# A change to a kernel

A Trainium2 kernel in raw Bass. Each change is traced through the code before it is run; then its result is given, and at the end why.

## The inputs

From the reference program:

~~~python
kernel_name = 'mk_adaln_ffn_d2_seqx_r4_fa6ca3'
~~~

The reference program's inputs, by name, type and shape:

~~~text
x: float32 [4, 512, 512]
cond_2048: float32 [4, 512]
L0_cond_W_ih: float32 [512, 1536]
L0_cond_W_hh: float32 [512, 1536]
L0_cond_b_ih: float32 [1536]
L0_cond_b_hh: float32 [1536]
L0_ffn_weight: float32 [512, 512]
L0_ffn_lora_A: float32 [8, 16, 512]
L0_ffn_lora_B: float32 [8, 512, 16]
L0_ffn_router_w: float32 [8, 512]
L1_ffn_gate_w: float32 [8, 512]
L1_ffn_gate_b: float32 [8]
L1_ffn_w1: float32 [8, 1024, 512]
L1_ffn_b1: float32 [8, 1024]
L1_ffn_w2: float32 [8, 512, 512]
L1_ffn_b2: float32 [8, 512]
~~~

## The kernel

This version passes the check below. Parts that the changes do not touch are left out, as marked.

~~~python
import numpy as np
import concourse.bass as bass
from concourse import mybir
from contextlib import ExitStack
F32 = mybir.dt.float32
F16 = mybir.dt.float16
I32 = mybir.dt.int32
U32 = mybir.dt.uint32
AX = mybir.AxisListType.X
ACT = mybir.ActivationFunctionType
ALU = mybir.AluOpType
B, T, D = 4, 512, 512
P = 128
K = D // P
TB = 64
NB = T // TB
N = B * TB
G3 = 3 * K
E = 8
RANK = 16
HALF = (K * 2 * D + K * D) // 2
UPW = K * 2 * D
PER = 5
# ... lines 24 to 30 stand in the diff
FB = T // FT
FN = B * FT
NT = (2 * FN + E * (P - 1)) // P
SLOT = 6
HEAD = 29
TAIL = 9
EVEN, ODD = (NT + 1) // 2, NT // 2
assert NT == 15 and HEAD + NT * SLOT + TAIL == FT
# ... lines 39 to 101 left out
    v, at, n = (1 + s // FIRST, s % FIRST, FIRST) if s < TB else (5 + (s - TB) // LATER, (s - TB) % LATER, LATER)
# ... lines 103 to 107 left out
def adaln_ffn_kernel(nc, x, h0, grid, w_ih, w_hh, b_ih, b_hh, w_base, lora_a, lora_b, w_router,
                     w_gate, b_gate, w_moe, b1, b2, ident, sel_all, iota_e, iota_f, out):
    scratch = nc.dram_tensor("moe_split", (2 * E, P, 2, HALF), F16).ap()
    gates_in = nc.dram_tensor("gates_in", (NB, P, GIB), F32).ap()
    up_rows = nc.dram_tensor("up_rows", (2, 2 * K * E, P), F16).ap()
    x_rows = nc.dram_tensor("x_rows", (NT * P, 2 * D), F16).ap()
    y_rows = nc.dram_tensor("y_rows", (NT * P, D), F32).ap()
    ctx = ExitStack()
    with ctx:
        def sb(name, shape, dt):
            return ctx.enter_context(nc.sbuf_tensor(name, shape, dt))
# ... lines 119 to 122 left out
        whh = sb("whh", [P, 2, K, 3 * D], F16)
        wih = sb("wih", [P, 2, K, 3 * D], F16)
        wm = sb("wm", [P, 2, 2, 2, HALF], F16)
        wbase = sb("wbase", [P, 2, K, D], F16)
        wlr = sb("wlr", [P, 2, K, RW], F16)
        wlb = sb("wlb", [P, 2, D], F16)
        wgs = sb("wgs", [P, 2, K, E], F16)
        gm = sb("gm", [P, 2, B, K, D], F16)
        gi = sb("gi", [P, 2, G3, B, TB], F32)
        hxs = sb("hxs", [P, 2, 2, K, B, FT], F16)
        xr = sb("xr", [P, K, B, FT], F32)
        x1 = sb("x1", [P, K, B, FT], F32)
        x1s = sb("x1s", [P, 2, K, B, FT], F16)
        brow = sb("brow", [P, 2, 2 * D], F16)
        b2w = sb("b2w", [RANKS, D], F16)
        mix = sb("mix", [P, B, RANKS], F16)
        mixt = sb("mixt", [RANKS, B, P], F16)
        bg = sb("bg", [P, E], F32)
        idt = sb("idt", [P, P], F32)
        id16 = sb("id16", [P, P], F16)
        tri = sb("tri", [P, P], F16)
        ones = sb("ones", [P, P], F16)
        ones_as = sb("ones_as", [P, P], F16)
        iote = sb("iote", [P, E], F32)
        iott = sb("iott", [P, 2 * E], F32)
        iotf = sb("iotf", [P, 2 * K], F32)
        bi = sb("bi", [P, G3], F32)
        bh = sb("bh", [P, G3], F32)
        b1s = sb("b1s", [P, E, 2, K], F32)
        hh = sb("hh", [P, K * B, 2], F32)
# ... lines 153 to 158 stand in the diff
        na = sb("na", [P, K * B, GROUP], F32)
        omz = sb("omz", [P, K * B, 2], F32)
        seq_h = sb("seq_h", [P, K * B, 2], F32)
        lg = sb("lg", [P, B, E], F32)
        top = sb("top", [P, B, E], F32)
        tix = sb("tix", [P, B, E], U32)
        tif = sb("tif", [P, B, 2], F32)
        tdf = sb("tdf", [P, B, 2], F32)
# ... lines 167 to 170 left out
        both = sb("both", [P, B, E], F16)
# ... lines 172 to 188 left out
        gws = sb("gws", [P, 2, B, K, E], F16)
        neg16 = sb("neg16", [P, P], F16)
# ... lines 191 to 196 left out
        ring_w = [wm[:, 0], wm[:, 1],
                  whh[:, :, :, :].rearrange("p w k n -> p (w k n)").rearrange("p (a b n) -> p a b n", a=2, b=2),
                  gi[:, :, :, :, :].rearrange("p a m b t -> p (a m b t)").bitcast(F16).rearrange(
                      "p (a b n) -> p a b n", a=2, b=2)]
        spare_rows = hxs[:, FB % 2].rearrange("p a k b t -> p (a k b t)")
        ring_b = [brow[:, 0], brow[:, 1], spare_rows[:, 0:2 * D], spare_rows[:, 2 * D:4 * D]]
        h_in = na[:, :, :].rearrange("p a o -> p (a o)")[:, 0:K * B]
        x1_f = x1[:, :, :, :].rearrange("p k b t -> p (k b t)")
        xr_f = xr[:, :, :, :].rearrange("p k b t -> p (k b t)")
        x1s_f = x1s[:, :, :, :, :].rearrange("p a k b t -> p (a k b t)")
        x1s_f32 = x1s_f.bitcast(F32)
        wih_f = wih[:, :, :, :].rearrange("p w k n -> p (w k n)")
        xs = [hxs[:, 1].rearrange("p a k b t -> p (a k b t)")[:, i * 2 * K * N:(i + 1) * 2 * K * N].rearrange(
            "p (a k n) -> p a k n", a=2, k=K) for i in range(2)]
        xv = xr_f[:, 0:K * N].rearrange("p (k n) -> p k n", k=K)
        stage_l0 = xr_f[:, K * N:2 * K * N]
        gmt = [v.bitcast(F16).rearrange("p (a k n) -> p a k n", a=2, k=K) for v in
# ... lines 214 to 219 stand in the diff
        b2_rows = brow[0:E, 1, 0:2 * D].rearrange("p (a n) -> p a n", a=2)
        zeros = gm[:, 0, B - 1, 0:2].rearrange("p k n -> p (k n)")
        def unit(i, n=1):
            return wih_f[:, i * 2 * D:(i + n) * 2 * D]
        xg = [unit(i) for i in range(2)]
        xgt, yt = (unit(i).rearrange("p (a k n) -> p a k n", a=2, k=K) for i in (2, 6))
        sig = unit(3).bitcast(F32)
# ... lines 227 to 233 left out
        bank_g = [pb(f"bank_g{i}") for i in range(2)]
        bank = [pb(f"bank{i}") for i in range(4)]
        bank_l = [pb(f"bank_l{i}") for i in range(2)]
        half_l = [bk[:, :].bitcast(F16).rearrange("p (a k n) -> p a k n", a=2, k=K) for bk in bank_l]
        bank_glu, bank_lin, bank_down = bank[0:3]
        bank_xt = bank[3][:, :].bitcast(F16).rearrange("p (a k n) -> p a k n", a=2, k=K)
        bank_yt = half_l[0]
        p_low = [bk[:, 0:2 * RW].rearrange("p (b c) -> p b c", c=RW) for bk in bank_l]
        p_log, p_rank = (bank_l[1][:, i * B * E:(i + 1) * B * E].rearrange("p (b e) -> p b e", e=E) for i in range(2))
        p_count = bank_l[1][:, 2 * B * E:(2 * B + 1) * E]
        p_gw = bank_l[1][:, 2 * P:2 * P + B * K * E].rearrange("p (b k e) -> p b k e", b=B, k=K)
        h = hh[:, :, 1:2].rearrange("p (k b) o -> p k (b o)", b=B)
        hs_cols, early_cols = (v[:, :, :].rearrange("p g i -> p (g i)") for v in (hs, hs_early))
        hs_new = hs[:, :, :].rearrange("p g i -> p i g")[:, 4:6]
        hs_hi, hs_lo = hs_new[:, 0], hs_new[:, 1]
        early_scan = early_cols.rearrange("p (c s) -> p s c", s=4)[:, 0]
        early_hi = hs_early[:, :, 4]
# ... lines 251 to 257 stand in the diff
                 (("r", rz[:, 0:K * B]), ("seq_n", seq_n), ("na", na), ("omz", omz), ("seq_h", seq_h), ("hh", hh))}
# ... lines 259 to 265 stand in the diff
            sample_mm x2_hi x2_sub x2_lo gate_mm pick_done rank_mm slots_done eid_done hot_done scattered
            xt_mm xt_out up_mm sig_done lin_done y_done y_hi y_lo yt_mm yt_out down_mm d_out
            scaled combined back_mm final_done out_stored
        """.split()
        S = {n: sem(n) for n in names}
        stage_in = [sem("stage_in_a"), sem("stage_in_b")]
        stored = [sem("stored_a"), sem("stored_b")]
        gi_stored = [sem("gi_stored_a"), sem("gi_stored_b")]
# ... lines 274 to 288 left out
        def up_at(at):
            return slice(at % HALF, at % HALF + D)
# ... lines 291 to 293 left out
            return f * (ODD if par else EVEN) + h
        @block.sync
        def _(sp):
            for q in range(3):
                sp.dma_start(part_of(wm32[0], q), part_of(w_ih, q)).then_inc(wih_in[q], 16)
                if q == 0:
                    sp.dma_start(xv, x[0]).then_inc(S["x_in"], 16)
                    for dst, src in ((bi[:, :], b_ih), (bh[:, :], b_hh), (h_in, h0.rearrange("p k b -> p (k b)")),
# ... lines 302 to 311 stand in the diff
            def load_half(n):
                sp.dma_start(wm32[0][:, n % 2 * HALF:(n % 2 + 1) * HALF], w_moe[n]).then_inc(stage_in[n % 2], 16)
            def load_l0(q):
                if q:
                    sp.wait_ge(S["l0_split"], q)
                if q < 2:
                    sp.dma_start(stage_l0, w_base[:, q * 2 * D:(q + 1) * 2 * D]).then_inc(S["l0_in"], 16)
                if q == 2:
# ... lines 320 to 324 left out
            def gi_half(v, q):
                sp.wait_ge(S["gi_done"], v * G3 + (q + 1) * (G3 // 2))
                at = 1 if v < 5 else 0
                m = slice(q * G3 // 2, (q + 1) * G3 // 2)
# ... lines 329 to 331 left out
            sp.dma_start(g_in, grid[0:1].to_broadcast([P, D])).then_inc(S["grid_in"], 16)
# ... lines 333 to 336 left out
            for s in range(FT):
                if s in PUT:
                    sp.wait_ge(S["h_ready"], s + 1)
# ... lines 340 to 343 left out
                if s in GRID_LOAD:
                    b = GRID_LOAD[s]
                    sp.wait_ge(S["grid_chain"], (b - 1) * GRID_CHAIN + 1)
                    sp.dma_start(g_in, grid[b:b + 1].to_broadcast([P, D])).then_inc(S["grid_in"], 16)
# ... lines 348 to 374 left out
            def expert_of(f, j):
                if j < E:
                    return slice(j, j + 1)
# ... lines 378 to 429 left out
            for f in range(FB - 1):
                g = f + 1
                sp.wait_ge(S["h_ready"], g * FT + 1)
# ... lines 433 to 436 left out
                for j in range(2):
                    sp.wait_ge(S["h_ready"], g * FT + 5 + 5 * j)
# ... lines 439 to 443 left out
                for j in range(NT):
# ... lines 445 to 451 left out
                    if j == 6 and g + 1 < FB:
                        sp.wait_ge(S["h_ready"], g * FT + TB + 1)
# ... lines 454 to 456 left out
            sp.wait_ge(S["h_ready"], FB * FT + 1)
# ... lines 458 to 478 left out
        def _(pe):
            mm = nc.tensor.matmul
            def gru(t):
                pe.wait_ge(S["h_hi"], t + 1)
                for k in range(K):
                    for j in range(K):
                        at = j * 3 * P
                        mm(bank_g[0][32 * j:32 * j + 32, 0:2 * P], early_cols[:, 8 * B * k:8 * B * (k + 1)],
                           whh[:, 1, k, at:at + 2 * P], start=(k == 0), stop=False)
                pe.wait_ge(S["h_ready"], t + 1)
                for k in range(K):
                    for j in range(K):
                        at = j * 3 * P
# ... lines 492 to 504 stand in the diff
                if j == 0 and v * G3 + m >= len(bank):
                    pe.wait_ge(S["gi_done"], v * G3 + (m + 1 - len(bank)))
                i = mm(bank[m % len(bank)][:, 0:N], wih[:, w, k, m * P:(m + 1) * P],
                       xs[v % 2][:, a, k],
                       start=(j == 0), stop=(j == len(GI) - 1))
                if j == len(GI) - 1:
                    i.then_inc(S["gi_mm"], 1)
            def low(f, half):
                for c in range(2):
                    for j, (k, w, a) in enumerate(LOW):
                        i = mm(p_low[half][:, c], hxs[:, f % 2, a, k, half * 2 + c], wlr[:, w, k],
                               start=(j == 0), stop=(j == len(LOW) - 1))
                i.then_inc(S["low_mm"], 1)
            def base(f, lo, hi):
                for o, k, w, a in BASE[lo:hi]:
                    mm(bank[o][:, :], wbase[:, w, k, o * P:(o + 1) * P],
                       hxs[:, f % 2, a, k].rearrange("p b t -> p (b t)"),
                       start=(k == 0 and w == 0 and a == 0), stop=False, skip_group_check=True)
            def lora(f, o):
                for w, a in PARTS:
                    i = mm(bank[o][:, :], wlb[:, w, o * P:(o + 1) * P], axs[:, a],
                           start=False, stop=(a == 1), skip_group_check=True)
                i.then_inc(S["l0_mm"], 1)
            def sample(f, lo, hi):
                for b, k, w, a in SAMPLE[lo:hi]:
                    if (b, w, a) == (0, 0, 0):
                        pe.wait_ge(S["x1_lo"], f * K + k + 1)
                    i = mm(bank[b][:, :], x1s[:, a, k, b], gm[:, w, b, k],
# ... lines 533 to 535 left out
            def sub_hi(f, b):
                pe.wait_ge(S["x2_hi"], f * B + b + 1)
                mm(bank[b][:, :], neg16[:, :], x2s[b][:, 0], start=False, stop=True, skip_group_check=True
                   ).then_inc(S["x2_sub"], 1)
            def gate(f, b):
                if b == 0:
                    pe.wait_ge(S["x1_lo"], (f + 1) * K)
                for j, (k, w, a) in enumerate(LOW):
                    i = mm(p_log[:, b], x1s[:, a, k, b], gws[:, w, b, k], start=(j == 0), stop=(j == len(LOW) - 1))
                i.then_inc(S["gate_mm"], 1)
            def rank(f):
                pe.wait_ge(S["pick_done"], f + 1)
                for b in range(B):
                    for c in range(b + 1):
                        mm(p_rank[:, b], (tri if c == b else ones)[:, :], both[:, c], start=(c == 0), stop=(c == b))
                for c in range(B):
                    i = mm(p_count, ones[:, :], both[:, c], start=(c == 0), stop=(c == B - 1))
                i.then_inc(S["rank_mm"], 1)
            def head(s, f):
                if s == 0:
                    pe.wait_ge(S["h_kept"], (f + 1) * FT + 1)
# ... lines 557 to 564 left out
                if s == 5:
                    pe.wait_ge(S["axw_done"], f * 2 + 2)
                    for b in range(B):
                        i = nc.tensor.transpose(bank_l[0][:, b * P:(b + 1) * P], axw[:, b].rearrange("p e r -> p (e r)"),
                                                idt[:, :])
# ... lines 570 to 597 left out
            def pick_rows(f, j):
                pe.wait_ge(S["x2_lo"], (f + 1) * B)
                pe.wait_ge(S["hot_done"], j + 1)
                for a in range(2):
                    for k in range(K):
                        for b in range(B):
                            i = mm(bank_g[a][:, k * P:(k + 1) * P], x2s[b][:, a, k * P:(k + 1) * P], hot[:, j, b],
                                   start=(b == 0), stop=(b == B - 1))
                i.then_inc(S["xt_mm"], 1)
            def keep_busy(f, s):
                if s == min(IDLE):
                    pe.wait_ge(S["slots_done"], f + 1)
                for _ in range(IDLE.get(s, 0)):
                    mm(bank_l[1][:, :], id16[:, :], gm[:, 0, 0, 0], start=True, stop=True, skip_group_check=True)
# ... lines 612 to 620 left out
            def up(f, h, par, u):
# ... lines 622 to 626 left out
                for n in range(*UP_CUT[u]):
# ... lines 628 to 630 left out
                    if k is None:
                        mm(bk[:, :], ones_as[0:2, :], ring_b[j % ring(f)][0:2, half * D:(half + 1) * D],
                           start=False, stop=True).then_inc(S["up_mm"], 1)
                    else:
                        at = k * 2 * D + half * D
                        mm(bk[:, :], xgt[:, a, k], weights(f, j)[:, at // HALF, w, up_at(at)], start=(c == 0), stop=False)
# ... lines 637 to 642 left out
            def down(f, h, par, u):
# ... lines 644 to 648 left out
                for n in range(*DOWN_CUT[u]):
                    k, w, a = DOWN[n]
                    i = mm(bank_down[:, :], yt[:, a, k], weights(f, j)[:, 1, w, up_at(UPW + k * D)],
# ... lines 652 to 668 left out
            def last_down(f, i):
                if i < 2:
                    down(f, NT // 2, 0, 3 + i)
                if i >= 5:
# ... lines 673 to 675 left out
                    for k in range(K):
                        nc.tensor.transpose(bank[b][:, k * P:(k + 1) * P], got[b][0][:, k * P:(k + 1) * P], idt[:, :])
                        r = mm(bank[b][:, k * P:(k + 1) * P], b2w[:, k * P:(k + 1) * P], mixt[:, b],
                               start=False, stop=True, skip_group_check=True)
                    r.then_inc(S["back_mm"], 1)
            def blk(g, gru_on):
                f = g - 1
                def step(s):
                    if gru_on:
                        gru(g * FT + s)
                for s in range(HEAD):
                    step(s)
# ... lines 688 to 690 left out
                for u in range(SLOT):
                    step(HEAD + u)
                    slot(f, 0, 0, u, first=True)
                for it in range(ODD - 1):
                    for par in (1, 0):
                        for u in range(SLOT):
                            step(it * 2 * SLOT + (HEAD + SLOT + (1 - par) * SLOT + u))
                            slot(f, it + (1 - par), par, u)
                for j in (NT - 2, NT - 1):
                    for u in range(SLOT):
                        step(HEAD + j * SLOT + u)
                        slot(f, j // 2, j % 2, u, more=j + 1 < NT)
                for i in range(TAIL):
                    step(HEAD + NT * SLOT + i)
# ... lines 705 to 707 left out
            def turn_grid(b, j):
# ... lines 709 to 711 left out
                for a in range(2):
                    for k in range(K):
                        i = nc.tensor.transpose(half_l[0][:, a, k], gm[:, a, b, k, j * P:(j + 1) * P], id16[:, :])
                i.then_inc(S["gmt_mm"], 1)
            def gate_grid(b, k):
                pe.wait_ge(S["gmt_out"], (b + 1) * K)
                pe.wait_ge(S["l0_split"], 4)
                for n, (j, w, a) in enumerate(LOW):
                    i = mm(p_gw[:, b, k], gmt[j][:, a, k], wgs[:, w, j], start=(n == 0), stop=(n == len(LOW) - 1))
                i.then_inc(S["gw_mm"], 1)
            pe.wait_ge(S["x_split"], 1)
            for m in range(G3):
                if m % K == 0:
# ... lines 725 to 730 stand in the diff
                v, at, n = visit(s)
                if v is not None:
                    if at == 0 or (v, at) == (1, 2):
                        pe.wait_ge(S["x_split"], v + 1) if GIS[v][at] else None
                    for m, j in GIS[v][at]:
                        gi_piece(v, m, j)
                if s in TURN_AT:
# ... lines 738 to 740 left out
                if s == B1_AT:
                    nc.tensor.transpose(bank_l[1][0:2 * K * E, 0:P], b1s[:, :, :, :].rearrange("p e g k -> p (e g k)"), idt[:, :]
# ... lines 743 to 751 left out
        def _(act):
            def run(dst, src, func, **kw):
                return nc.scalar.activation(dst, src, func, **kw)
            def gates_now(t, col):
                act.wait_ge(S["n_pre"], t)
                now = gi[:, col // TB, :, :, col % TB:col % TB + 1]
                run(ext.unsqueeze(3), now[:, 0:2 * K], ACT.Copy)
                run(seq_n[:, :, GROUP - 1:GROUP].rearrange("p (k b) o -> p k b o", b=B), now[:, 2 * K:], ACT.Copy
                    ).then_inc(S["now_in"], 1)
            def gru_rz(t):
                act.wait_ge(S["rz_pre"], t + 1)
                run(r_new.rearrange("p a o -> p (a o)"), pre[:, :, :].rearrange("p m b -> p (m b)"),
                    ACT.Sigmoid, scale=1 / PS).then_inc(S["rz_done"], 1)
            def gru_n(t):
                act.wait_ge(S["n_pre"], t + 1)
                run(seq_h[:, :, 0:1], n_new, ACT.Tanh, scale=1 / PS).then_inc(S["n_done"], 1)
# ... lines 768 to 772 left out
            def gi_out(v, m):
# ... lines 774 to 776 left out
                run(gi[:, 1 if 0 < v < 5 else 0, m], bank[m % len(bank)][:, 0:N].rearrange("p (b t) -> p b t", b=B),
                    ACT.Identity, bias=bi[:, m:m + 1]).then_inc(S["gi_done"], 1)
            def x_hi(v):
# ... lines 780 to 782 left out
                run(xs[v % 2][:, 0], xv, ACT.Copy, scale=AS).then_inc(S["x_hi"], 1)
            def moe_hi(c):
# ... lines 785 to 790 left out
                run(wm[:, 1, q % 2, 0, lo:hi], wm32[0][:, q % 2 * HALF + lo:q % 2 * HALF + hi],
                    ACT.Copy, scale=WS).then_inc(S["moe_hi"], 1)
            def grid_abs(b, k):
                act.wait_ge(S["grid_chain"], b * GRID_CHAIN + 2)
                run(g_a, g_t, ACT.Abs, scale=-1.0, bias=iotf[:, k:k + 1]).then_inc(S["grid_a"], 1)
            def grid_hat(b, k):
# ... lines 797 to 801 left out
                run(g_r, g_a, ACT.Relu, scale=-WS, bias=ws_col[:, 0:1]).then_inc(S["grid_r"], 1)
                act.wait_ge(S["grid_r"], i + 1)
                run(gm[:, 0, b, k], g_r, ACT.Copy).then_inc(S["grid_hi"], 1)
            def grid_out(b, j):
# ... lines 806 to 808 left out
                run(gmt[j], half_l[0], ACT.Copy).then_inc(S["gmt_out"], 1)
            def l0_hi(q):
                act.wait_ge(S["l0_in"], (16, 32, 64, 96)[q])
                if q < 2:
                    run(wbase[:, 0, 2 * q:2 * q + 2].rearrange("p k n -> p (k n)"), stage_l0, ACT.Copy, scale=WS
                        ).then_inc(S["l0_hi"], 1)
                if q == 2:
                    run(wlr[:, 0, :, 0:P], stage_l0[:, 0:D].rearrange("p (k n) -> p k n", k=K), ACT.Copy, scale=WS)
                    run(wlb[:, 0], stage_l0[:, D:2 * D], ACT.Copy, scale=WS).then_inc(S["l0_hi"], 1)
                if q == 3:
                    run(wlr[:, 0, :, P:], stage_l0[:, 0:K * E].rearrange("p (k n) -> p k n", k=K), ACT.Copy, scale=WS)
                    run(wgs[:, 0], stage_l0[:, K * E:2 * K * E].rearrange("p (k n) -> p k n", k=K), ACT.Copy, scale=WS
                        ).then_inc(S["l0_hi"], 1)
            def prelude(s):
                v, at, n = visit(s)
                if s == 0:
                    run(id16[:, :], idt[:, :], ACT.Copy)
                    run(neg16[:, :], idt[:, :], ACT.Copy, scale=-WS)
                if s == B2_AT:
                    run(b2_rows[:, 0], b2f, ACT.Copy).then_inc(S["b2_hi"], 1)
# ... lines 829 to 841 left out
                if s == GW_HI:
                    act.wait_ge(S["gw_mm"], B * K)
                    run(gws[:, 0], p_gw, ACT.Copy, scale=1 / WS).then_inc(S["gw_hi"], 1)
                if s + 1 in L0_AT:
                    l0_hi(L0_AT.index(s + 1))
                if s == B1_AT + 1:
                    act.wait_ge(S["b1_mm"], 1)
                    run(b1_rows[:, 0], bank_l[1][0:2 * K * E, 0:P], ACT.Copy, scale=WS).then_inc(S["b1_hi"], 1)
            def head(s, f):
                if s in (3, 17):
                    which = int(s == 17)
                    act.wait_ge(S["top_diff"], f * 2 + which + 1)
                    run(tpr[:, which], tdf[:, :, :], ACT.Sigmoid, scale=1 / PS).then_inc(S["top_prob"], 1)
                if s == 5:
                    act.wait_ge(S["axt_mm"], f + 1)
                    run(axs[:, 0], bank_l[0][:, :], ACT.Copy, scale=LORA_SCALE / WS).then_inc(S["ax_hi"], 1)
                if 8 <= s < 8 + K:
                    act.wait_ge(S["x1_done"], f * K + s - 7)
                    run(x1s[:, 0, s - 8], x1[:, s - 8], ACT.Copy, scale=AS).then_inc(S["x1_hi"], 1)
# ... lines 861 to 870 left out
                if s == 24:
                    act.wait_ge(S["mix_mm"], f + 1)
                    run(mixt[:, :, :], half_l[0][0:RANKS, 0], ACT.Copy).then_inc(S["mix_out"], 1)
# ... lines 874 to 877 left out
            def x2_hi(f, b):
                act.wait_ge(S["sample_mm"], f * B + b + 1)
                run(x2s[b][:, 0], bank[b][:, :], ACT.Copy, scale=1 / WS).then_inc(S["x2_hi"], 1)
            def x2_lo(f, b):
                act.wait_ge(S["x2_sub"], f * B + b + 1)
                run(x2s[b][:, 1], bank[b][:, :], ACT.Copy, scale=1 / WS).then_inc(S["x2_lo"], 1)
            def rows_out(f, h, par):
                act.wait_ge(S["xt_mm"], f * NT + (2 * h + par) + 1)
                if f == FB - 1 and 2 * h + par < PICKED:
                    run(xgt[:, 0].rearrange("p k n -> p (k n)"), bank_g[0][:, :], ACT.Copy)
                    run(xgt[:, 1].rearrange("p k n -> p (k n)"), bank_g[1][:, :], ACT.Copy).then_inc(S["xt_out"], 1)
                else:
                    run(xgt, bank_xt, ACT.Copy).then_inc(S["xt_out"], 1)
            def down_out(f, h, par):
                act.wait_ge(S["down_mm"], f * NT + (2 * h + par) + 1)
                act.wait_ge(y_stored[par], 16 * (uses(f, h, par) + 1))
                run(yo[par], bank_down[:, :], ACT.Copy, scale=1 / PS).then_inc(S["d_out"], 1)
            def slot(f, h, par, u, first=False, more=True):
                j = 2 * h + par
                if u == 1:
                    act.wait_ge(S["up_mm"], 2 * (f * NT + j) + 1)
                    run(sig, bank_glu[:, :], ACT.Sigmoid, scale=1.702 / PS).then_inc(S["sig_done"], 1)
# ... lines 900 to 902 left out
                if u == 4:
                    act.wait_ge(S["y_done"], f * NT + j + 1)
                    run(ys[:, 0], yf, ACT.Copy).then_inc(S["y_hi"], 1)
                if u == 5:
# ... lines 907 to 909 left out
                    run(yt, bank_yt, ACT.Copy).then_inc(S["yt_out"], 1)
            def end(f, i):
                if i == 1:
                    down_out(f, NT // 2, 0)
                if 4 <= i < 4 + B:
                    b = i - 4
                    act.wait_ge(gathered[b], (f + 1) * 32)
                    run(got[b][0], got[b][0], ACT.Copy, scale=tpr[:, 1, b, 0:1]).then_inc(S["scaled"], 1)
            def blk(g, gru_on):
                f = g - 1
                def step(s):
                    if gru_on:
                        gru(g * FT + s, s + 1 if s + 1 < FT else None)
                for s in range(HEAD):
                    step(s)
# ... lines 925 to 927 left out
                for u in range(SLOT):
                    step(HEAD + u)
                    slot(f, 0, 0, u, first=True)
                for it in range(ODD - 1):
                    for par in (1, 0):
                        for u in range(SLOT):
                            step(it * 2 * SLOT + (HEAD + SLOT + (1 - par) * SLOT + u))
                            slot(f, it + (1 - par), par, u)
                for j in (NT - 2, NT - 1):
                    for u in range(SLOT):
                        step(HEAD + j * SLOT + u)
                        slot(f, j // 2, j % 2, u, more=j + 1 < NT)
                for i in range(TAIL):
                    step(HEAD + NT * SLOT + i)
# ... lines 942 to 946 left out
            run(warm, warm, ACT.Sigmoid)
            for q in range(3):
                act.wait_ge(wih_in[q], 16)
                run(part_of(wih[:, 0].rearrange("p k n -> p (k n)"), q), part_of(wm32[0], q), ACT.Copy,
                    scale=WS).then_inc(S["wih_hi"], 1)
                if q == 0:
                    x_hi(0)
            act.wait_ge(S["setup_dve"], 2)
            for q in range(3):
                act.wait_ge(whh_in[q], 16)
                for k in range(K):
                    run(strips(0, q, k), part_of(wm32[1], q)[:, k].rearrange("p (m j c) -> p m j c", m=K, c=32),
                        ACT.Copy, scale=WS).then_inc(S["whh_hi"], 1)
                for m in range(q * K, (q + 1) * K):
                    gi_out(0, m)
# ... lines 962 to 967 stand in the diff
                ends = s + 1 in (TB, FT)
                gru(s, None if ends else s + 1)
                prelude(s)
                if ends:
                    act.wait_ge(S["gi_done"], 5 * G3 if s + 1 == TB else NB * G3)
                    gates_now(s + 1, (s + 1) % FT)
            for g in range(1, FB):
# ... lines 975 to 977 left out
        def _(dve):
            V = nc.vector
            tt_, ts_, stt_ = V.tensor_tensor, V.tensor_scalar, V.scalar_tensor_tensor
            def gru(t):
                n = [0]
                def link(i):
                    n[0] += 1
                    i.then_inc(S["gru_chain"], 1)
                    dve.wait_ge(S["gru_chain"], t * GRU_CHAIN + n[0])
                dve.wait_ge(S["gates_mm"], t * 2 + 1)
                link(V.transpose(rows, bank_g[0][:, 0:2 * P].rearrange("p (m c) -> p m c", c=32)))
                dve.wait_ge(S["now_in"], t + 1)
                V.tensor_reduce(pre[:, :, :], terms, AX, ALU.add).then_inc(S["rz_pre"], 1)
                dve.wait_ge(S["gates_mm"], t * 2 + 2)
                link(V.transpose(rows_n, bank_g[1][:, 0:P].rearrange("p (g q s) -> p g q s", q=4, s=2)))
                dve.wait_ge(S["rz_done"], t + 1)
                V.tensor_tensor_scan(pairs["na"], pairs["r"], pairs["seq_n"], 0.0, ALU.mult, ALU.add
                                     ).then_inc(S["n_pre"], 1)
                tt_(seq_h[:, :, 1:2], z_new, hh[:, :, 1:2], ALU.mult)
                link(ts_(omz[:, :, 1:2], z_new, -AS, AS, ALU.mult, ALU.add))
                dve.wait_ge(S["n_done"], t + 1)
                V.tensor_tensor_scan(early_scan, pairs["omz"], pairs["seq_h"], 0.0, ALU.mult, ALU.add
                                     ).then_inc(S["h_hi"], 1)
                V.tensor_tensor_scan(pairs["hh"], pairs["omz"], pairs["seq_h"], 0.0, ALU.mult, ALU.add
                                     ).then_inc(S["h_new"], 1)
                dve.wait_ge(S["h_hi"], t + 2)
                dve.wait_ge(S["h_kept"], t + 1)
                V.tensor_copy(hs_hi, early_hi)
                dve.wait_ge(S["h_new"], t + 1)
                tt_(hs_lo, hh[:, :, 1], early_hi, ALU.subtract).then_inc(S["h_ready"], 1)
            def x_lo(v, q):
                dve.wait_ge(S["x_hi"], v + 1)
                k = slice(2 * q, 2 * q + 2)
                i = stt_(xs[v % 2][:, 1, k], xv[:, k], AS, xs[v % 2][:, 0, k], ALU.mult, ALU.subtract)
                if q:
                    i.then_inc(S["x_split"], 1)
            def moe_lo(c):
# ... lines 1015 to 1017 left out
                stt_(wm[:, 1, q % 2, 1, lo:hi], wm32[0][:, q % 2 * HALF + lo:q % 2 * HALF + hi],
                     WS, wm[:, 1, q % 2, 0, lo:hi], ALU.mult, ALU.subtract).then_inc(S["moe_lo"], 1)
            def l0_lo(q, half):
                dve.wait_ge(S["l0_hi"], q + 1)
                if q < 2:
                    k = 2 * q + half
                    i = stt_(wbase[:, 1, k], stage_l0[:, half * D:(half + 1) * D], WS, wbase[:, 0, k],
                             ALU.mult, ALU.subtract)
                else:
                    n = D if q == 2 else K * E
                    src = stage_l0[:, half * n:(half + 1) * n]
                    w, c = ((wlr, slice(0, P)), (wlb, None)) [half] if q == 2 else ((wlr, slice(P, RW)), (wgs, None))[half]
                    if w is wlb:
                        i = stt_(wlb[:, 1], src, WS, wlb[:, 0], ALU.mult, ALU.subtract)
                    else:
                        c = c or slice(0, E)
                        i = stt_(w[:, 1, :, c], src.rearrange("p (k n) -> p k n", k=K), WS, w[:, 0, :, c],
                                 ALU.mult, ALU.subtract)
                if half:
                    i.then_inc(S["l0_split"], 1)
            def grid_op(b, j):
# ... lines 1039 to 1042 left out
                if j == 0:
                    i = ts_(g_t, g_in, 1.0, 0.5 * (D - 1), ALU.add, ALU.mult)
                elif j == 1:
                    i = ts_(g_t, g_t, 0.0, float(D - 1), ALU.max, ALU.min)
                else:
                    dve.wait_ge(S["grid_hi"], b * K + j - 1)
                    i = tt_(gm[:, 1, b, j - 2], g_r, gm[:, 0, b, j - 2], ALU.subtract)
                i.then_inc(S["grid_chain"], 1)
            def prelude(s):
# ... lines 1052 to 1058 left out
                if s == B2_AT + 1:
                    dve.wait_ge(S["b2_hi"], 1)
                    tt_(b2_rows[:, 1], b2f, b2_rows[:, 0], ALU.subtract).then_inc(S["b2_split"], 1)
                if s == TRI_AT:
                    dve.wait_ge(S["const_set"], 1)
                    step(V.tensor_tensor_scan(tri[:, :], ones_f[:, :], idt[:, :], 0.0, ALU.mult, ALU.add))
                    step(tt_(tri[:, :], tri[:, :], idt[:, :], ALU.subtract))
                if s in GRID_DVE:
                    grid_op(*GRID_DVE[s])
                if s == GW_HI + 1:
                    dve.wait_ge(S["gw_hi"], 1)
                    stt_(gws[:, 1], p_gw, 1 / WS, gws[:, 0], ALU.mult, ALU.subtract).then_inc(S["gw_split"], 1)
                    dve.wait_ge(S["b1_hi"], 1)
                    stt_(b1_rows[:, 1], bank_l[1][0:2 * K * E, 0:P], WS, b1_rows[:, 0], ALU.mult, ALU.subtract
# ... lines 1073 to 1082 left out
            def route_a(which, f):
                if which:
                    dve.wait_ge(S["gate_mm"], f * B + B)
                    link(tt_(lg[:, :, :], p_log, bg[:, :].unsqueeze(1).to_broadcast([P, B, E]), ALU.add))
                else:
                    dve.wait_ge(S["low_mm"], f * 2 + 2)
                    V.tensor_copy(lg[:, 0:2], p_low[0][:, :, P:])
                    link(V.tensor_copy(lg[:, 2:4], p_low[1][:, :, P:]))
                for b in range(B):
                    i = V.max(top[:, b], lg[:, b])
                link(i)
            def route_b():
                for b in range(B):
                    i = V.max_index(tix[:, b], top[:, b], lg[:, b])
                tt_(tdf[:, :, 0:1], top[:, :, 0:1], top[:, :, 1:2], ALU.subtract)
                tt_(tdf[:, :, 1:2], top[:, :, 1:2], top[:, :, 0:1], ALU.subtract).then_inc(S["top_diff"], 1)
                link(i)
                link(V.tensor_copy(tif[:, :, :], tix[:, :, 0:2]))
            def route_c():
                link(tt_(pick[:, :, :, :], iote[:, :].unsqueeze(1).unsqueeze(1).to_broadcast([P, B, 2, E]),
                         tif[:, :, :].unsqueeze(3).to_broadcast([P, B, 2, E]), ALU.is_equal))
            def head(s, f):
# ... lines 1105 to 1108 left out
                if s == 3:
                    route_c()
                    dve.wait_ge(S["top_prob"], f * 2 + 1)
                    link(tt_(tw[:, :, :, :], pick[:, :, :, :], tpr[:, 0].unsqueeze(3).to_broadcast([P, B, 2, E]), ALU.mult))
                    link(tt_(dense[:, :, :], tw[:, :, 0], tw[:, :, 1], ALU.add))
                if s == 4:
                    for q in range(2):
                        tt_(axw[:, 2 * q:2 * q + 2], p_low[q][:, :, 0:P].rearrange("p b (e r) -> p b e r", e=E),
                            dense[:, 2 * q:2 * q + 2].unsqueeze(3).to_broadcast([P, 2, E, RANK]), ALU.mult
                            ).then_inc(S["axw_done"], 1)
                if s == 6:
                    dve.wait_ge(S["ax_hi"], f + 1)
                    stt_(axs[:, 1], bank_l[0][:, :], LORA_SCALE / WS, axs[:, 0], ALU.mult, ALU.subtract
                         ).then_inc(S["ax_lo"], 1)
                if 7 <= s < 7 + K:
# ... lines 1124 to 1129 left out
                    stt_(x1[:, o].rearrange("p b t -> p (b t)"), bank[o][:, :], 1 / PS,
                         xr[:, o].rearrange("p b t -> p (b t)"), ALU.mult, ALU.add).then_inc(S["x1_done"], 1)
                if 11 <= s < 11 + K:
                    o = s - 11
                    dve.wait_ge(S["x1_hi"], f * K + o + 1)
                    stt_(x1s[:, 1, o].rearrange("p b t -> p (b t)"), x1[:, o].rearrange("p b t -> p (b t)"), AS,
                         x1s[:, 0, o].rearrange("p b t -> p (b t)"), ALU.mult, ALU.subtract).then_inc(S["x1_lo"], 1)
# ... lines 1137 to 1139 left out
                if s == 18:
                    dve.wait_ge(S["rank_mm"], f + 1)
                    link(tt_(over[:, :, :], p_count.unsqueeze(2).to_broadcast([P, E, K]),
                             full[:, :].unsqueeze(1).to_broadcast([P, E, K]), ALU.is_gt))
                    tt_(place[:, :, :], p_rank, own_at[:, :].unsqueeze(1).to_broadcast([P, B, E]), ALU.add)
                    link(V.tensor_reduce(tiles[:, :], over[:, :, :], AX, ALU.add))
                    link(V.tensor_tensor_scan(last[:, :], ones_f[:, 0:E], tiles[:, :], 0.0, ALU.mult, ALU.add))
                    link(tt_(first[:, :], last[:, :], tiles[:, :], ALU.subtract))
                if s == 19:
                    link(stt_(beyond[:, :], first[:, :], float(P), over_at[:, :], ALU.mult, ALU.add))
                    link(stt_(past[:, :, :], p_rank, float(P), beyond[:, :].unsqueeze(1).to_broadcast([P, B, E]),
                              ALU.is_ge, ALU.mult))
                    link(tt_(place[:, :, :], place[:, :, :], past[:, :, :], ALU.add))
                    link(tt_(tw[:, :, :, :], pick[:, :, :, :], place[:, :, :].unsqueeze(2).to_broadcast([P, B, 2, E]),
                             ALU.mult))
                    link(V.tensor_reduce(slot_f[:, :, :], tw[:, :, :, :], AX, ALU.add))
                    V.tensor_copy(slot_u[:, :, :], slot_f[:, :, :]).then_inc(S["slots_done"], 1)
                if s == 20 and f == FB - 1:
                    link(V.tensor_tensor_scan(count, ones_f[:, :], ones_f[:, :], 0.0, ALU.mult, ALU.add))
                    for j in range(PICKED):
                        link(ts_(in_tile[:, j], slot_f[:, :, :], 1.0 - P * j, None, ALU.add))
                        link(tt_(equal, count.unsqueeze(1).unsqueeze(1).to_broadcast([P, B, 2, P]),
                                 in_tile[:, j].unsqueeze(3).to_broadcast([P, B, 2, P]), ALU.is_equal))
                        tt_(hot[:, j], equal[:, :, 0], equal[:, :, 1], ALU.add).then_inc(S["hot_done"], 1)
                        dve.wait_ge(S["hot_done"], j + 1)
                if s == 21:
                    link(tt_(upto[:, :, :], last[:, :].unsqueeze(1).to_broadcast([P, 2 * E, E]),
                             iott[:, :].unsqueeze(2).to_broadcast([P, 2 * E, E]), ALU.is_le))
                    link(V.tensor_reduce(eid_f[:, :], upto[:, :, :], AX, ALU.add))
                    ts_(eid[:, :], eid_f[:, :], float(E - 1), None, ALU.min).then_inc(S["eid_done"], 1)
                if s == 22:
                    dve.wait_ge(S["top_prob"], f * 2 + 2)
                    link(tt_(tw[:, :, :, :], pick[:, :, :, :], tpr[:, 1].unsqueeze(3).to_broadcast([P, B, 2, E]), ALU.mult))
                    link(tt_(dense[:, :, :], tw[:, :, 0], tw[:, :, 1], ALU.add))
                if s == 23:
# ... lines 1175 to 1177 left out
                    link(V.tensor_copy(parts[:, :, 0:2], dense[:, :, :].unsqueeze(2).to_broadcast([P, B, 2, E])))
                    tt_(parts[:, :, 2], dense[:, :, :], parts[:, :, 0], ALU.subtract).then_inc(S["mix_done"], 1)
            def slot(f, h, par, u):
                j = 2 * h + par
                if u == 2:
                    dve.wait_ge(S["up_mm"], 2 * (f * NT + j) + 2)
                    dve.wait_ge(S["sig_done"], f * NT + j + 1)
                    tt_(sig, bank_lin[:, :], sig, ALU.mult).then_inc(S["lin_done"], 1)
                if u == 3:
                    dve.wait_ge(S["lin_done"], f * NT + j + 1)
                    stt_(yf, bank_glu[:, :], AS / (PS * PS), sig, ALU.mult, ALU.mult).then_inc(S["y_done"], 1)
                if u == 4:
                    dve.wait_ge(S["y_hi"], f * NT + j + 1)
                    tt_(ys[:, 1], yf, ys[:, 0], ALU.subtract).then_inc(S["y_lo"], 1)
            def end(f, i):
# ... lines 1193 to 1197 left out
                if 4 <= i < 4 + B:
                    b = i - 4
                    dve.wait_ge(S["scaled"], f * B + b + 1)
                    stt_(got[b][0], got[b][1], tpr[:, 1, b, 1:2], got[b][0], ALU.mult, ALU.add
                         ).then_inc(S["combined"], 1)
            def blk(g, gru_on):
                f = g - 1
                def step(s):
                    if gru_on:
                        gru(g * FT + s)
                for s in range(HEAD):
                    step(s)
                    head(s, f)
                for u in range(SLOT):
                    step(HEAD + u)
                    slot(f, 0, 0, u)
                for it in range(ODD - 1):
                    for par in (1, 0):
                        for u in range(SLOT):
                            step(it * 2 * SLOT + (HEAD + SLOT + (1 - par) * SLOT + u))
                            slot(f, it + (1 - par), par, u)
                for j in (NT - 2, NT - 1):
                    for u in range(SLOT):
                        step(HEAD + j * SLOT + u)
                        slot(f, j // 2, j % 2, u)
                for i in range(TAIL):
                    step(HEAD + NT * SLOT + i)
                    end(f, i)
            n = [0]
            def step(i):
                n[0] += 1
                i.then_inc(S["setup_dve"], 1)
                dve.wait_ge(S["setup_dve"], n[0])
            dve.wait_ge(S["bias_in"], 16 * 6)
            step(tt_(bi[:, 0:2 * K], bi[:, 0:2 * K], bh[:, 0:2 * K], ALU.add))
            step(ts_(bi[:, :], bi[:, :], PS, None, ALU.mult))
            for q in range(3):
                dve.wait_ge(S["wih_hi"], q + 1)
                stt_(part_of(wih[:, 1].rearrange("p k n -> p (k n)"), q), part_of(wm32[0], q), WS,
                     part_of(wih[:, 0].rearrange("p k n -> p (k n)"), q), ALU.mult, ALU.subtract
                     ).then_inc(S["wih_split"], 1)
                if q == 0:
                    x_lo(0, 0)
                    x_lo(0, 1)
            for clean in (rz, omz):
                step(V.memset(clean[:, :, :], 0.0))
            step(V.memset(hh[:, :, :], 0.0))
# ... lines 1245 to 1252 stand in the diff
            step(V.tensor_copy(early_hi, hh[:, :, 1]))
            V.tensor_copy(hs_hi, early_hi).then_inc(S["h_hi"], 1)
            tt_(hs_lo, hh[:, :, 1], early_hi, ALU.subtract).then_inc(S["h_ready"], 1)
            step(V.memset(ws_col[:, :], WS))
            for q in range(3):
                for k in range(K):
                    dve.wait_ge(S["whh_hi"], q * K + k + 1)
                    for m in range(K):
                        i = stt_(strips(1, q, k)[:, m], part_of(wm32[1], q)[:, k, m * P:(m + 1) * P].rearrange(
                            "p (j c) -> p j c", c=32), WS, strips(0, q, k)[:, m], ALU.mult, ALU.subtract)
# ... lines 1263 to 1270 left out
        def _(pool):
            Q = nc.gpsimd
            def keep(t, par, col):
                pool.wait_ge(S["h_ready"], t + 2)
                Q.tensor_copy(hxs[:, par, :, :, :, col].rearrange("p s k b -> p s (k b)"), hs_new
                              ).then_inc(S["h_kept"], 1)
            def scatter(f, b):
# ... lines 1278 to 1281 left out
                for c in range(2):
                    Q.indirect_dma_start(x_rows, bass.IndirectOffsetOnAxis(ap=slot_u[:, b, c:c + 1], axis=0),
                                         unit(7 + b), None).then_inc(S["scattered"], 16)
            def gather(f, b):
# ... lines 1286 to 1289 left out
                for c in range(2):
                    Q.indirect_dma_start(got[b][c], None, y_rows,
                                         bass.IndirectOffsetOnAxis(ap=slot_u[:, b, c:c + 1], axis=0)
                                         ).then_inc(gathered[b], 16)
            def blk(g, gru_on):
# ... lines 1295 to 1304 left out
                end = HEAD + NT * SLOT
                steps(0, 20)
                for b in range(B):
                    steps(20 + b, 21 + b)
                    scatter(f, b)
                steps(20 + B, end + 2)
                for b in range(B):
                    steps(end + 2 + b, end + 3 + b)
# ... lines 1313 to 1318 stand in the diff
                Q.sem_inc(s, 16)
            Q.memset(zeros, 0.0).then_inc(S["zero_set"], 1)
            Q.memset(b2w[:, :], 0.0)
            Q.memset(mix[:, :, :], 0.0).then_inc(S["mix_zero"], 1)
            for const, value in ((ones, 1.0), (ones_as, AS), (ones_f, 1.0)):
                Q.memset(const[:, :], value)
            pool.wait_ge(S["const_in"], 16 * 3)
            Q.tensor_copy(iott[:, 0:E], iote[:, :])
            Q.tensor_scalar(iott[:, E:], iote[:, :], float(E), None, ALU.add)
            Q.tensor_scalar(full[:, :], iote[:, 0:K], float(P), float(P), ALU.mult, ALU.add)
            Q.tensor_scalar(own_at[:, :], iote[:, :], float(P), None, ALU.mult)
            Q.tensor_scalar(over_at[:, :], iote[:, :], -float(P), float(P * (E - 1)), ALU.mult, ALU.add
# ... lines 1331 to 1336 left out
def kernel(**inputs):
# ... lines 1338 to 1350 left out
    arrays = {
# ... lines 1352 to 1367 left out
        "ident": eye,
        "sel_all": _np.repeat(eye[:E, :E], P, axis=1).reshape(E, E, P),
        "iota_e": _np.broadcast_to(_np.arange(E, dtype=_np.float32), (P, E)),
        "iota_f": (_np.arange(2 * D, dtype=_np.float32) % D - _np.repeat([0, 1], D)).astype(_np.float32).reshape(2 * K, P).T,
# ... lines 1372 to 1381 left out
~~~

## The check

Each version is built for the chip and then run in the instruction-level simulator with its race detector on. The run must end, and the outputs must be finite and agree with the reference within bounds. A version can fail by a data race, a semaphore race, a deadlock, NaN or inf, wrong values, a read of memory that it has not written, or a refusal by the build. The simulator fills memory that was never written with NaN and refuses most reads of bytes that still belong to an earlier tile.

## Change 1, to the kernel above

~~~diff
--- before.py
+++ after.py
@@ -24,7 +24,7 @@
 CUTS = tuple(HALF * i // PER for i in range(PER + 1))
 GIB = G3 * N
 LORA_SCALE = 32.0 / RANK
-GROUP = 4
+GROUP = 3
 AS, WS = 16.0, 64.0
 PS = AS * WS
 FT = P
@@ -153,6 +153,8 @@
         hs = sb("hs", [P, K * B, 8], F16)
         hs_early = sb("hs_early", [P, K * B, 8], F16)
         xt = sb("xt", [P, 2 * K, 64], F32)
+        bias_w = sb("bias_w", [P, K], F32)
+        bias_s = sb("bias_s", [P, 2, K], F16)
         xt_n = sb("xt_n", [P, 4, K * B, GROUP], F32)
         pre = sb("pre", [P, 2 * K, B], F32)
         rz = sb("rz", [P, 2 * K * B, GROUP], F32)
@@ -214,6 +216,10 @@
                (x1s_f32[:, 0:D], x1s_f32[:, 2 * D:3 * D], xr_f[:, K * N:K * N + D], xr_f[:, K * N + D:K * N + 2 * D])]
         wm32 = [wm[:, i].rearrange("p a b n -> p (a b n)").bitcast(F32) for i in range(2)]
         g_t, g_a, g_r = (x1_f[:, i * D:(i + 1) * D] for i in range(3))
+        bias_d = x1_f[:, 3 * D:4 * D].bitcast(F16).rearrange("p (w k n) -> p w k n", w=2, k=K)
+        bias_at = gm[:, 1, 0, 0, 0:2 * P].rearrange("p (w n) -> p w n", w=2)
+        bias_rows = slice(P // 2, P // 2 + 2)
+        bias_n, bias_to = brow[bias_rows, 0, 0:D], brow[bias_rows, 0, D:D + 8 * B]
         g_in, spare = (x1s_f32[:, i * D:(i + 1) * D] for i in (1, 3))
         b2f = spare[0:E]
         b1_rows = brow[0:2 * K * E, 0, 0:2 * P].rearrange("p (a n) -> p a n", a=2)
@@ -251,7 +257,7 @@
         ext = xt[:, :, 9:16 * B:16]
         rows = xt[:, :, :].rearrange("p m (c o) -> p m c o", o=2)[:, :, :, 0]
         terms = xt[:, :, :].rearrange("p m (b i) -> p m b i", i=16)[:, :, :, 8:11]
-        rows_n = xt_n[:, :, :, 0:3:2].rearrange("p q g s -> p g q s")
+        rows_n = xt_n[:, :, :, 0:2].rearrange("p q g s -> p g q s")
         seq_n = xt_n[:, 2]
         r_new, z_new, n_new = rz[:, :, GROUP - 1:GROUP], rz[:, K * B:, GROUP - 1:GROUP], na[:, :, GROUP - 1:GROUP]
         pairs = {n: v[:, :, :].rearrange("p a o -> p (a o)") for n, v in
@@ -259,7 +265,7 @@
         names = """
             const_in bias_in b2_in mix_zero l0_in x_in grid_in block_in row_stored zeroed
             setup_dve zero_set const_set warm wih_hi whh_hi b2_hi b1_mm b1_hi l0_hi wih_split whh_split b1_split b2_split l0_split moe_lo moe_hi
-            h_hi h_new h_ready gates_mm now_in rz_pre n_pre rz_done n_done gru_chain h_kept
+            bias_two bias_diag bias_mm bias_row bias_sum h_hi h_new h_ready gates_mm now_in rz_pre n_pre rz_done n_done gru_chain h_kept
             x_hi x_split gi_mm gi_done grid_chain grid_a grid_r grid_hi
             gmt_mm gmt_out gw_mm gw_hi gw_split
             low_mm top_diff top_prob route_chain axw_done axt_mm mix_done mix_mm mix_out ax_hi ax_lo l0_mm x1_done x1_hi x1_lo
@@ -302,10 +308,10 @@
                                      (b1s[:, :, :, :], b1), (b2f, b2),
                                      (bg[:, :], b_gate.to_broadcast([P, E]))):
                         sp.dma_start(dst, src).then_inc(S["bias_in"], 16)
+            for dst, src in ((idt[:, :], ident), (iote[:, :], iota_e), (iotf[:, :], iota_f)):
+                sp.dma_start(dst, src).then_inc(S["const_in"], 16)
             for q in range(3):
                 sp.dma_start(part_of(wm32[1], q), part_of(w_hh, q)).then_inc(whh_in[q], 16)
-            for dst, src in ((idt[:, :], ident), (iote[:, :], iota_e), (iotf[:, :], iota_f)):
-                sp.dma_start(dst, src).then_inc(S["const_in"], 16)
             def load_x(v):
                 sp.wait_ge(S["x_split"], v)
                 sp.dma_start(xv, x[VISITS[v]]).then_inc(S["x_in"], 16)
@@ -492,13 +498,18 @@
                         i = mm(bank_g[0][32 * j:32 * j + 32, 0:2 * P], hs_cols[:, 8 * B * k:8 * B * (k + 1)],
                                whh[:, 0, k, at:at + 2 * P], start=False, stop=(k == K - 1))
                 i.then_inc(S["gates_mm"], 1)
+                if t == 0:
+                    pe.wait_ge(S["bias_row"], 1)
+                for j in range(K):
+                    mm(bank_g[1][32 * j:32 * j + 32, 0:P], bias_to, bias_n[:, j * P:(j + 1) * P],
+                       start=True, stop=False)
                 for k in range(K):
                     for w in range(2):
                         for j in range(K):
                             at = j * 3 * P + 2 * P
                             i = mm(bank_g[1][32 * j:32 * j + 32, 0:P], hs_cols[:, 8 * B * k:8 * B * (k + 1)],
                                    whh[:, w, k, at:at + P],
-                                   start=(k == 0 and w == 0), stop=(k == K - 1 and w == 1))
+                                   start=False, stop=(k == K - 1 and w == 1))
                 i.then_inc(S["gates_mm"], 1)
             def gi_piece(v, m, j):
                 k, w, a = GI[j]
@@ -725,6 +736,11 @@
                     pe.wait_ge(S["wih_split"], m // K + 1)
                 for j in range(len(GI)):
                     gi_piece(0, m, j)
+            pe.wait_ge(S["bias_diag"], 2)
+            for w in range(2):
+                i = mm(bank_l[1][:, :], bias_at[:, w], bias_d[:, w].rearrange("p k n -> p (k n)"),
+                       start=(w == 0), stop=(w == 1))
+            i.then_inc(S["bias_mm"], 1)
             pe.wait_ge(S["whh_split"], 3)
             for s in range(FT):
                 gru(s)
@@ -962,6 +978,9 @@
             act.wait_ge(S["bias_in"], 16 * 6)
             act.wait_ge(S["const_in"], 16 * 3)
             x_hi(1)
+            act.wait_ge(S["bias_mm"], 1)
+            run(bias_n.rearrange("p (j m c) -> p m j c", j=K, m=K),
+                bank_l[1][bias_rows, :].rearrange("p (m j c) -> p m j c", m=K, j=K), ACT.Copy).then_inc(S["bias_row"], 1)
             act.wait_ge(S["gi_done"], G3)
             gates_now(0, 0)
             for s in range(FT):
@@ -1245,8 +1264,8 @@
             for clean in (hs, hs_early):
                 step(V.memset(clean[:, :, :], 0.0))
             step(V.memset(rz[:, 0:K * B, 1:GROUP - 1], 1.0))
-            step(ts_(seq_n[:, :, 1:2].rearrange("p (k b) o -> p k (b o)", b=B),
-                     bh[:, 2 * K:3 * K].unsqueeze(2).to_broadcast([P, K, B]), PS, None, ALU.mult))
+            step(V.memset(bias_to, 0.0))
+            step(V.memset(bias_to[:, 4:8 * B:8], AS))
             step(ts_(b1s[:, :, 1], b1s[:, :, 1], 1.0, None, ALU.add))
             step(ts_(bg[:, :], bg[:, :], PS, None, ALU.mult))
             step(ts_(hh[:, :, 1:2], h_in.unsqueeze(2), AS, None, ALU.mult))
@@ -1313,6 +1332,22 @@
                     gather(f, b)
                 steps(end + 2 + B, FT)
             Q.memset(warm, 0.0).then_inc(S["warm"], 1)
+            Q.memset(bias_at, 0.0).then_inc(S["bias_sum"], 1)
+            pool.wait_ge(S["bias_sum"], 1)
+            for w in range(2):
+                Q.memset(bias_at[:, w, P // 2 + w:P // 2 + w + 1], 1.0)
+            pool.wait_ge(S["bias_in"], 16 * 6)
+            pool.wait_ge(S["const_in"], 16 * 3)
+            Q.tensor_scalar(bias_w[:, :], bh[:, 2 * K:], WS, None, ALU.mult).then_inc(S["bias_two"], 1)
+            pool.wait_ge(S["bias_two"], 1)
+            Q.tensor_copy(bias_s[:, 0], bias_w[:, :]).then_inc(S["bias_two"], 1)
+            pool.wait_ge(S["bias_two"], 2)
+            Q.tensor_tensor(bias_s[:, 1], bias_w[:, :], bias_s[:, 0], ALU.subtract).then_inc(S["bias_two"], 1)
+            pool.wait_ge(S["bias_two"], 3)
+            for w in range(2):
+                Q.tensor_tensor(bias_d[:, w], idt[:, :].unsqueeze(1).to_broadcast([P, K, P]),
+                                bias_s[:, w].unsqueeze(2).to_broadcast([P, K, P]), ALU.mult
+                                ).then_inc(S["bias_diag"], 1)
             for n in ("h_kept", "d_out"):
                 Q.sem_inc(S[n], 1)
             for s in y_stored:
~~~

### Trace

1. Hunks in order.
- `GROUP` goes 4 to 3: `xt_n`, `rz`, `na` shrink.
- New tensors `bias_w` [P,4] F32 and `bias_s` [P,2,4] F16.
- New views: `bias_d` on `x1_f`, `bias_at` on `gm[:,1,0,0]`, `bias_n` and `bias_to` on `brow` partitions 64 and 65.
- `rows_n` takes 0:2 instead of 0:3:2.
- The const loads move before the `w_hh` loads.
- PE `gru` gains four bias matmuls on `bank_g[1]`, and later ones lose `start`.
- PE gains a two-matmul group on `bank_l[1]`; ACT copies two rows out.
- DVE replaces the `seq_n` bias write by two memsets of `bias_to`.
- Pool builds `bias_at`, `bias_s`, `bias_d`.

2. Does the shorter scan compute the same thing? `rz` is cleared, then `rz[:, 0:K * B, 1:GROUP - 1]` sets only index 1 to 1. Index 2 is `r_new`. Over `seq_n = [a0, a1, gi]` the state goes a0, then a0+a1, then r*(a0+a1)+gi. The old sequence was row, bias, row, gi. The bias must now already be inside a0 or a1. `n_new` is `na` index 2, where the last state lands, and index 0 of r is 0, so each group restarts cleanly. The z half only uses index 2. `omz`, `seq_h` and `hh` have a fixed width of 2.

3. Where does a0 come from? The input of the transpose is 128 columns in four 32-blocks; the output runs (g, q, s) with q=4, s=2, so element c of block m is g=4m+c//8, q=(c%8)//2, s=c%2. `seq_n = xt_n[:, 2]` picks c%8 equal to 4 and 5. Those are the hi and lo columns of `hs[:, :, 4:6]`. `bias_to[:, 4:8*B:8]` sets columns 4, 12, 20, 28, so the bias reaches s=0 for b=0..3 and nothing else. All 16 g entries get indices 0 and 1 each step, and ACT writes index 2 in `gates_now`. Every read element is written.

4. Is the bias column order right? For strip j, column m*32+c of the weights is unit m*128+32j+c, by `"p (m j c) -> p m j c"` on the load side. `bias_n.rearrange("p (j m c) -> p m j c")` receives the bank in the order (m j c). At j=1, m=2, c=3 the source column is 256+32+3=291 and the destination is 128+64+3=195, read by strip 1 as column 67=2*32+3. Matching.

5. What does the bank hold? `bias_at[:, w]` has ones in column 64+w on every partition. Output row 64+w, column k*128+n is the sum over p of `idt[p,n]*bias_s[p,w,k]`, which is `bias_s[n,w,k]`. The w=0 pass starts and writes zeros in row 65; the w=1 pass adds lo there and zero to row 64. Copied with no scale, the K=2 matmul gives AS*(hi+lo)=AS*WS*bias=PS*bias, the old value. Splitting into two fp16 pieces keeps about 22 bits.

6. Are the operands legal? `bias_to` and `bias_n` both start at partition 64, a permitted row tile, with 2 rows; outputs start at 32j. The bank matmul is 512 fp32, one bank exactly. Pool touches only SBUF. ACT reads PSUM partitions 64:66 and writes the same SBUF partitions. `x1_f[:, 3*D:4*D]` is 512 fp32, hence 1024 F16 = 2*4*128. The broadcasts are [P,K,1] and [P,1,P] to [P,K,P]. Nothing found; growth in SBUF is 32 bytes against a reduction of 448.

7. Do the has_written bits hold on `bank_g[1]`? The Trainium skill's PSUM page says a first matmul clears the bank over the written quadrants only. Each bias matmul has `start=True` for its own quadrant j and writes 128 columns; the eight later ones per j have `start=False` and accumulate on those same columns. Clearing of j=1 does not reach j=0. The row tile is 64 for all four bias matmuls, so no two different small row tiles meet in that bank. The full-height matmuls follow in the same PE queue, and that page says PSUM writes land in issue order.

8. Could the early `bank_g[1]` write meet the DVE transpose of step t-1? It stands after `pe.wait_ge(S["h_ready"], t + 1)`. DVE raises that only after step t-1's linked transpose, so the read is over.

9. Pool ordering: the full memset of `bias_at` raises `bias_sum`, and the wait comes before the column memsets. These have no increment. Each Q7 core works its instructions in order, and `bias_diag` 2 needs all cores to finish a later instruction, so the columns are in. `bias_w`, `bias_s[:,0]`, `bias_s[:,1]` are separated by waits 1, 2, 3. `bh` and `idt` are covered by `bias_in` 96 (six DMAs: bi, bh, h_in, b1s, b2f, bg) and `const_in` 48. All increments of each count are awaited in full.

10. `bias_at` is later the target of `gm[:, 1, b, j-2]` at b=0, j=2. DVE waits there for `grid_hi` ≥ 1. ACT raises it from the prelude, after `act.wait_ge(S["bias_mm"], 1)`, which follows the PE read. Closed through ACT. `gm[:, 0, 0, 0]` written by ACT is the other half, and `zeros` is w=0, b=3.

11. `bias_d` occupies columns 3D to 4D of `x1`; `g_t, g_a, g_r` take 0 to 3D. The next printed writer is head `x1[:, o]` in a later block. `b2f` lives in `x1s`, not `x1`. Users in omitted lines cannot be checked.

12. `brow` rows 64, 65 must survive all 512 steps. `b1_rows` is partitions 0:64 and columns 0:256; `b2_rows` is 0:8. The ring is read as `ring_b[...][0:2, ...]`, from `up_rows`, whose leading dimension is 2. The load lines are left out, but no printed line touches partition 64. DVE's `bias_to` memsets are steps before `h_hi` rises, which PE awaits.

13. `bank_l[1]` reuse: `gate_grid`, the b1 transpose and `low` are later in PE order than gru(0), which waits `bias_row` 1. So the ACT read is finished first, with no collision.

14. Cycle question. PE finishes the v=0 pieces needing `wih_split` and `gi_done`, then waits for Pool. Pool waits only for DMAs that sync issues at the start without a printed wait. ACT has done its nine-plus `gi_out(0, m)` before waiting on `bias_mm`. PE in gru(0) waits on ACT, which does not need PE further. DVE needs `h_kept` 1 from Pool's later `sem_inc`, reached after the DMA waits. No loop. `setup_dve` rises by one more in total, yet `step` counts locally and ACT's wait for 2 concerns the first two steps.

15. Weighing: arithmetic, layout and ordering all come out consistent. The riskiest new access is the Pool-written `bias_at` inside `gm`, closed by the `grid_hi` wait behind ACT's `bias_mm` wait; the long life of `brow` 64:66 is next, resting on readers of rows 0:2. A pass is forecast, with some doubt left for omitted aliases.

Verdict before the run: it passes the check (chance of passing: 85 in 100).

### Result

The version passed the check. It also gave the right result on a Trainium2 chip.

## Why change 1 passed

A near version failed with a data race:

~~~text
RaceCondition: Serialization hazard (Pool instruction with Q7 core 4 writing SBUF partitions 64-79 then Pool instruction with Q7 core 0 writing SBUF partitions 64-79): the earlier instruction is Pool instruction #6 and engine Pool is only synchronized with Pool instructions through #4 when the current instruction issues; two Q7 cores both reading, or both writing, the same 16 SBUF partitions at the same time can corrupt data and hang the Pool engine (seen on trn2 hardware). Make the Pool engine wait for the earlier instruction's completion before it issues the current one.
Earlier instruction:
[cut]
~~~

From that version to this one:

~~~diff
--- before.py
+++ after.py
@@ -1265,4 +1265,6 @@
                 step(V.memset(clean[:, :, :], 0.0))
             step(V.memset(rz[:, 0:K * B, 1:GROUP - 1], 1.0))
+            step(V.memset(bias_to, 0.0))
+            step(V.memset(bias_to[:, 4:8 * B:8], AS))
             step(ts_(b1s[:, :, 1], b1s[:, :, 1], 1.0, None, ALU.add))
             step(ts_(bg[:, :], bg[:, :], PS, None, ALU.mult))
@@ -1332,9 +1334,7 @@
             Q.memset(warm, 0.0).then_inc(S["warm"], 1)
             Q.memset(bias_at, 0.0).then_inc(S["bias_sum"], 1)
-            Q.memset(bias_to, 0.0).then_inc(S["bias_sum"], 1)
-            pool.wait_ge(S["bias_sum"], 2)
+            pool.wait_ge(S["bias_sum"], 1)
             for w in range(2):
                 Q.memset(bias_at[:, w, P // 2 + w:P // 2 + w + 1], 1.0)
-            Q.memset(bias_to[:, 4:8 * B:8], AS)
             pool.wait_ge(S["bias_in"], 16 * 6)
             pool.wait_ge(S["const_in"], 16 * 3)
~~~

The easiest place to break is the pair of rows that start at partition 64, `bias_to` on `brow[bias_rows, ...]`. The rule comes from the message and the settled core map: a Pool instruction's Q7 cores are counted from its operand's start partition, and consecutive Pool instructions do not hold the cores together.

In the near version `Q.memset(bias_at, 0.0)` starts at partition 0, so core 4 writes partitions 64-79. `Q.memset(bias_to, 0.0)` starts at 64, so core 0 writes there, with no wait between. Different columns do not help, since the hazard is two cores on the same 16 partitions. That is likely the named pair; the message prints no operands. The later `bias_at` column memsets followed by `Q.memset(bias_to[:, 4:8 * B:8], AS)` have the same shape.

Here both `bias_to` writes are DVE steps, `step(V.memset(bias_to, 0.0))` and `step(V.memset(bias_to[:, 4:8 * B:8], AS))`. Each is awaited through `setup_dve`, and both precede the `h_hi` increment that PE awaits. The added Pool instructions that remain all start at partition 0, so each core keeps its own 16 partitions. The true dependency between the `bias_at` memsets, full memset before column memsets, is held by `pool.wait_ge(S["bias_sum"], 1)`.

The trace in hindsight. The forecast was right. Steps 2 to 5 decided the values: state a0+a1 before the gate input, source column 291 to 195, and a bias scaled by PS. Steps 7 to 10 closed the orders. Step 9 treated the Pool sequence as per-core order and waits, but never asked from which partition the cores are counted, the one risk the near run exposes; step 12 placed `bias_to` on DVE without seeing why that matters. Steps 10, 11 and 12 leaned in part on left-out lines (the prelude calls, aliases of `x1_f`, loads into `brow`); the run settles those doubts for this version.

To carry over. When small constant rows at a non-zero start partition are set up beside full-height Pool instructions, check which Q7 core serves each 16 partitions in neighbouring instructions, and whether a completion wait separates any two that differ.
